# A change to a kernel

A Trainium2 kernel in Tile for eight cores. Each change is traced through the code before it is run; then its result is given, and at the end why.

## The inputs

From the reference program:

~~~python
kernel_name = 'mk_flamingo_gated_d1_seqx_r4_1186a5'
~~~

The reference program's inputs, by name, type and shape, before any split over the cores:

~~~text
x: bfloat16 [32, 256, 256]
ctx_2048: bfloat16 [32, 77, 512]
g_xattn: bfloat16 [1]
g_ffn: bfloat16 [1]
L0_xattn_Wq: bfloat16 [256, 1024]
L0_xattn_Wkv: bfloat16 [512, 2048]
L0_xattn_null_kv: bfloat16 [2, 64]
L0_xattn_Wout: bfloat16 [1024, 256]
L0_xattn_ln_scale: bfloat16 [256]
L0_xattn_ln_bias: bfloat16 [256]
L0_ffn_Wr: bfloat16 [256, 32]
L0_ffn_br: bfloat16 [32]
L0_ffn_Wg_s: bfloat16 [256, 128]
L0_ffn_bg_s: bfloat16 [128]
L0_ffn_Wu_s: bfloat16 [256, 128]
L0_ffn_bu_s: bfloat16 [128]
L0_ffn_Wd_s: bfloat16 [128, 256]
L0_ffn_bd_s: bfloat16 [256]
L0_ffn_Wg: bfloat16 [32, 256, 128]
L0_ffn_bg: bfloat16 [32, 128]
L0_ffn_Wu: bfloat16 [32, 256, 128]
L0_ffn_bu: bfloat16 [32, 128]
L0_ffn_Wd: bfloat16 [32, 128, 256]
L0_ffn_bd: bfloat16 [32, 256]
~~~

## The kernel

This version passes the check below.

~~~python
import concourse.bass as bass
import concourse.tile as tile
from concourse import mybir
from concourse.kernels.custom_comms.mesh import tile_mesh_allgather_device
BF = mybir.dt.bfloat16
F32 = mybir.dt.float32
ALU = mybir.AluOpType
ACTF = mybir.ActivationFunctionType
AX = mybir.AxisListType
def input_shard_spec():
    ax = ("core_a", "core_b", "hbm")
    return {"x": (ax, None, None), "ctx_2048": (ax, None, None)}
def kernel(tc, ins, outs):
    nc = tc.nc
    ins = {k: v[tuple(slice(None) for _ in v.shape)] for k, v in ins.items()}
    out = outs[0][:, :, :]
    NB, J = 4, 78
    with (
        tc.sbuf_pool(name="per", bufs=1) as per,
        tc.sbuf_pool(name="rot", bufs=2) as rot,
        tc.psum_pool(name="ps", bufs=1) as ps,
        tc.tile_pool(name="dr", bufs=1, space=bass.MemoryType.DRAM) as dr,
    ):
        NBUF = {"w": 3, "a": 2, "x": 1, "y0": 1, "y1": 1}
        rings = {"w": [0, ["w"]], "a": [0, ["a", "y0", "a", "y1", "x"]]}
        marks = set()
        def P(ring, shape, dt, name):
            r = rings[ring]
            tag = r[1][r[0] % len(r[1])]
            r[0] += 1
            return ps.tile(shape, dt, tag=tag, bufs=NBUF[tag], name=name)
        def W(shape, dt=F32, name="w"):
            return P("w", shape, dt, name)
        def A(shape, dt=F32, name="a"):
            return P("a", shape, dt, name)
        cx = per.tile([77, 4, 512], BF, tag="cx", name="cx")
        cv = ins["ctx_2048"].rearrange("b m c -> m b c")
        nc.sync.dma_start(out=cx[:, :, 0:256], in_=cv[:, :, 0:256])
        nc.sync.dma_start(out=cx[:, :, 256:512], in_=cv[:, :, 256:512])
        nkt = per.tile([128, 1], BF, name="nkt")
        nkd = ins["L0_xattn_null_kv"].rearrange("t (d o) -> t d o", o=1)
        nc.scalar.dma_start(out=nkt[0:64, :], in_=nkd[0])
        nc.scalar.dma_start(out=nkt[64:128, :], in_=nkd[0])
        xs = per.tile([128, 8, 256], BF, name="xs")
        xv = ins["x"].rearrange("b (s p) d -> p (b s) d", p=128)
        wkv = per.tile([128, 4, 2048], BF, tag="wkv", name="wkv")
        wkv_d = ins["L0_xattn_Wkv"].rearrange("(k p) f -> p k f", p=128)
        nc.sync.dma_start(out=wkv[:, :, 0:256], in_=wkv_d[:, :, 0:256])
        nc.sync.dma_start(out=xs[:, 0:2], in_=xv[:, 0:2])
        nc.sync.dma_start(out=wkv[:, :, 256:512], in_=wkv_d[:, :, 256:512])
        nc.sync.dma_start(out=wkv[:, :, 512:1024], in_=wkv_d[:, :, 512:1024])
        wq = per.tile([128, 2, 1024], BF, name="wq")
        nc.sync.dma_start(out=wq[:], in_=ins["L0_xattn_Wq"].rearrange("(k p) f -> p k f", p=128))
        V = per.tile([J, NB, 16, 65], BF, name="V")
        nc.gpsimd.memset(V[:, :, :, 64:65], 1.0)
        nvd = ins["L0_xattn_null_kv"][1:2, :].unsqueeze(1).to_broadcast([1, 64, 64])
        nc.sync.dma_start(out=wkv[:, :, 1024:1536], in_=wkv_d[:, :, 1024:1536])
        nc.sync.dma_start(out=wkv[:, :, 1536:2048], in_=wkv_d[:, :, 1536:2048])
        nc.sync.dma_start(out=V[77:78, :, :, 0:64].rearrange("p b h d -> p (b h) d"), in_=nvd)
        nc.sync.dma_start(out=xs[:, 2:8], in_=xv[:, 2:8])
        wo = per.tile([128, 8, 256], BF, name="wo")
        nc.sync.dma_start(out=wo[:], in_=ins["L0_xattn_Wout"].rearrange("(k p) f -> p k f", p=128))
        gg = per.tile([128, 2], BF, name="gg")
        nc.sync.dma_start(out=gg[:, 0:1], in_=ins["g_xattn"].unsqueeze(0).to_broadcast([128, 1]))
        nc.sync.dma_start(out=gg[:, 1:2], in_=ins["g_ffn"].unsqueeze(0).to_broadcast([128, 1]))
        lsb = per.tile([128, 2, 256], BF, name="lsb")
        nc.sync.dma_start(out=lsb[:, 0, :], in_=ins["L0_xattn_ln_scale"].unsqueeze(0).to_broadcast([128, 256]))
        nc.sync.dma_start(out=lsb[:, 1, :], in_=ins["L0_xattn_ln_bias"].unsqueeze(0).to_broadcast([128, 256]))
        brb = per.tile([128, 32], BF, name="brb")
        nc.sync.dma_start(out=brb[:], in_=ins["L0_ffn_br"].unsqueeze(0).to_broadcast([128, 32]))
        wr = per.tile([128, 2, 32], BF, name="wr")
        nc.sync.dma_start(out=wr[:], in_=ins["L0_ffn_Wr"].rearrange("(p k) e -> p k e", k=2))
        bias_n = per.tile([66, 128], BF, name="bias_n")
        nc.sync.dma_start(out=bias_n[0:32, :], in_=ins["L0_ffn_bg"])
        nc.sync.dma_start(out=bias_n[32:33, :], in_=ins["L0_ffn_bg_s"].unsqueeze(0))
        nc.sync.dma_start(out=bias_n[33:65, :], in_=ins["L0_ffn_bu"])
        nc.sync.dma_start(out=bias_n[65:66, :], in_=ins["L0_ffn_bu_s"].unsqueeze(0))
        wg = per.tile([128, 33, 2, 128], BF, name="wg")
        wu = per.tile([128, 33, 2, 128], BF, name="wu")
        wd = per.tile([128, 33, 256], BF, name="wd")
        nc.sync.dma_start(out=wg[:, 32], in_=ins["L0_ffn_Wg_s"].rearrange("(p k) i -> p k i", k=2))
        nc.sync.dma_start(out=wu[:, 32], in_=ins["L0_ffn_Wu_s"].rearrange("(p k) i -> p k i", k=2))
        nc.sync.dma_start(out=wd[:, 32], in_=ins["L0_ffn_Wd_s"])
        bda = per.tile([33, 256], BF, name="bda")
        nc.sync.dma_start(out=bda[0:32, :], in_=ins["L0_ffn_bd"])
        nc.sync.dma_start(out=bda[32:33, :], in_=ins["L0_ffn_bd_s"].unsqueeze(0))
        for s in range(0, 32, 8):
            nc.sync.dma_start(out=wg[:, s:s + 8], in_=ins["L0_ffn_Wg"][s:s + 8].rearrange("e (p k) i -> p e k i", k=2))
            nc.sync.dma_start(out=wu[:, s:s + 8], in_=ins["L0_ffn_Wu"][s:s + 8].rearrange("e (p k) i -> p e k i", k=2))
            nc.sync.dma_start(out=wd[:, s:s + 8], in_=ins["L0_ffn_Wd"][s:s + 8].rearrange("e i h -> i e h"))
        zero = per.tile([128, 512], BF, name="zero")
        nc.vector.memset(zero[:], 0.0)
        warm = W([128, 512], name="warm")
        for _ in range(8):
            nc.tensor.matmul(warm[:], lhsT=zero[:, 0:128], rhs=zero[:], start=True, stop=True)
        ident = per.tile([128, 128], BF, name="ident")
        nc.vector.memset(ident[:], 0.0)
        nc.gpsimd.affine_select(out=ident[:], in_=ident[:], compare_op=ALU.not_equal, fill=1.0,
                                base=0, pattern=[[-1, 128]], channel_multiplier=1)
        mhalf = per.tile([128, 2], F32, name="mhalf")
        nc.vector.memset(mhalf[:], -0.5)
        wT = per.tile([33, 1024], BF, name="wT")
        wdram = dr.tile([32, 1024], BF, name="wdram")
        xnT = per.tile([128, 2, 1024], BF, name="xnT")
        x1 = per.tile([128, 8, 256], F32, name="x1")
        cT = per.tile([128, 4, NB * 77], BF, name="cT")
        kT = per.tile([128, 8, NB, J], BF, name="kT")
        sel = per.tile([128, 8, J], BF, name="sel")
        mwide = per.tile([128, 8, 128], BF, name="mwide")
        bgu = per.tile([128, 66], F32, name="bgu")
        bgh = per.tile([128, 33], F32, name="bgh")
        tg = per.tile([128, 2], F32, name="tg")
        ls2 = per.tile([128, 256], F32, name="ls2")
        lb2 = per.tile([128, 256], F32, name="lb2")
        nc.vector.memset(sel[:], 0.0)
        nc.vector.memset(mwide[:], 0.0)
        nc.vector.memset(wT[32:33, :], 1.0)
        def const1():
            for base in (0, -64):
                nc.gpsimd.affine_select(out=sel[:], in_=sel[:], compare_op=ALU.not_equal, fill=-1.0,
                                        base=base, pattern=[[-1, 8], [0, J]], channel_multiplier=1)
        def const2():
            nc.scalar.activation(out=tg[:], in_=gg[:], func=ACTF.Tanh)
            nc.vector.tensor_scalar(out=ls2[:], in0=lsb[:, 0, :], scalar1=tg[:, 0:1], scalar2=None, op0=ALU.mult)
            nc.vector.tensor_scalar(out=lb2[:], in0=lsb[:, 1, :], scalar1=tg[:, 0:1], scalar2=None, op0=ALU.mult)
        def biasT():
            pb = A([128, 66], BF, name="pb")
            nc.tensor.transpose(out=pb[:], in_=bias_n[:], identity=ident[0:66, 0:66])
            nc.vector.tensor_copy(out=bgu[:], in_=pb[:])
            nc.vector.tensor_scalar(out=bgh[:], in0=pb[:, 0:33], scalar1=0.5, scalar2=None, op0=ALU.mult)
        pows = [None]
        def ln_stats(src, n, eps, tag):
            st = rot.tile([128, n, 6], F32, tag=tag + "st", name="st")
            mv = rot.tile([128, n, 2], F32, tag=tag + "mv", name="mv", bufs=4)
            rs = rot.tile([128, n], F32, tag=tag + "rs", name="rs", bufs=4)
            for i, s in enumerate(src):
                nc.vector.bn_stats(out=st[:, i, :], in_=s)
                nc.vector.bn_aggr(out=mv[:, i, :], in_=st[:, i, :])
            nc.gpsimd.tensor_scalar(out=rs[:], in0=mv[:, :, 1], scalar1=float(eps), scalar2=None, op0=ALU.add)
            pows[0] = nc.gpsimd.tensor_tensor(out=rs[:], in0=rs[:], in1=mhalf[:, 0:n], op=ALU.pow)
            return mv, rs
        def ln1_stats(b):
            mv, rs = ln_stats([xs[:, 2 * b + i, :] for i in range(2)], 2, 1e-5, "l1")
            xn = rot.tile([128, 2, 256], BF, tag="xn", name="xn")
            for i in range(2):
                nc.vector.tensor_scalar(out=xn[:, i, :], in0=xs[:, 2 * b + i, :], scalar1=mv[:, i, 0:1],
                                        scalar2=rs[:, i:i + 1], op0=ALU.subtract, op1=ALU.mult)
            xns[b] = xn
        xns = {}
        def ln1(b):
            xn = xns[b]
            pt = A([128, 2, 256], BF, name="pt")
            for i in range(2):
                for k in range(2):
                    nc.tensor.transpose(out=pt[:, k, i * 128:(i + 1) * 128], in_=xn[:, i, k * 128:(k + 1) * 128],
                                        identity=ident[:])
            nc.vector.tensor_copy(out=xnT[:, :, b * 256:(b + 1) * 256], in_=pt[:])
        def ctxT():
            nc.vector.tensor_copy(out=kT[:, :, :, 77], in_=nkt[:].unsqueeze(2).to_broadcast([128, 8, NB]))
            for kk in range(2):
                pc = W([128, 2, NB, 78], BF, name="pc")
                for k in range(2):
                    for b in range(NB):
                        c0 = (2 * kk + k) * 128
                        nc.tensor.transpose(out=pc[:, k, b, 0:77], in_=cx[:, b, c0:c0 + 128], identity=ident[0:77, 0:77])
                nc.scalar.copy(out=cT[:, 2 * kk:2 * kk + 2].rearrange("p k (b j) -> p (k b) j", j=77),
                               in_=pc[:, :, :, 0:77].rearrange("p k b j -> p (k b) j"))
        def kproj(m):
            pk = W([128, NB, 77], name="pk")
            for k in range(4):
                mm = nc.tensor.matmul(pk[:].rearrange("p b j -> p (b j)"), lhsT=wkv[:, k, m * 128:(m + 1) * 128],
                                 rhs=cT[:, k], start=k == 0, stop=k == 3)
            nc.scalar.copy(out=kT[:, m, :, 0:77], in_=pk[:])
            return mm
        def vproj0(hh):
            pv = W([77, 512], name="pv")
            for k in range(4):
                nc.tensor.matmul(pv[:], lhsT=cT[:, k, 0:77], rhs=wkv[:, k, 1024 + hh * 512:1024 + (hh + 1) * 512],
                                 start=k == 0, stop=k == 3)
            nc.scalar.copy(out=V[0:77, 0, hh * 8:(hh + 1) * 8, 0:64], in_=pv[:].rearrange("p (h d) -> p h d", h=8))
        def vproj(c, hh):
            r0, nr = c * 128, (128, 103)[c]
            pv = W([128, 512], name="pv")
            for k in range(4):
                nc.tensor.matmul(pv[0:nr, :], lhsT=cT[:, k, 77 + r0:77 + r0 + nr],
                                 rhs=wkv[:, k, 1024 + hh * 512:1024 + (hh + 1) * 512], start=k == 0, stop=k == 3)
            vs = rot.tile([128, 512], BF, tag="vs", name="vs")
            nc.scalar.copy(out=vs[0:nr, :], in_=pv[0:nr, :])
            for b in range(1, 4):
                lo, hi = max(r0, (b - 1) * 77), min(r0 + nr, b * 77)
                if lo < hi:
                    nc.sync.dma_start(out=V[lo - (b - 1) * 77:hi - (b - 1) * 77, b, hh * 8:(hh + 1) * 8, 0:64],
                                      in_=vs[lo - r0:hi - r0, :].rearrange("p (h d) -> p h d", h=8))
        qTs = {}
        def qproj(b, j):
            if j == 0:
                qTs[b] = rot.tile([128, 8, 256], BF, tag="qT", name="qT", bufs=3)
            pq = A([128, 2, 256], name="pq")
            for i in range(2):
                m = 2 * j + i
                for k in range(2):
                    nc.tensor.matmul(pq[:, i, :], lhsT=wq[:, k, m * 128:(m + 1) * 128],
                                     rhs=xnT[:, k, b * 256:(b + 1) * 256], start=k == 0, stop=k == 1)
            nc.scalar.mul(out=qTs[b][:, 2 * j:2 * j + 2, :], in_=pq[:], mul=0.125)
        def attn(b):
            for j in range(4):
                qproj(b, j)
                yield
            qT = qTs[b]
            mT = rot.tile([128, 256], BF, tag="mT", name="mT")
            for tt in range(2):
                t = 2 * b + tt
                for q in range(2):
                    ss = [A([128, 4, J], name="s%d" % o) for o in range(2)]
                    for i in range(4):
                        p = 4 * q + i
                        for o in range(2):
                            nc.tensor.matmul(ss[o][:, i, :], lhsT=qT[64 * o:64 * o + 64, p, tt * 128:(tt + 1) * 128],
                                             rhs=kT[64 * o:64 * o + 64, p, b, :], start=True, stop=True)
                    for o in range(2):
                        nc.vector.reduce_max(out=mwide[:, t, 64 * o + 4 * q:64 * o + 4 * q + 4], in_=ss[o][:], axis=AX.X)
                    yield
            pm = A([128, 256], BF, name="pm")
            for tt in range(2):
                nc.tensor.transpose(out=pm[:, tt * 128:(tt + 1) * 128], in_=mwide[:, 2 * b + tt, :], identity=ident[:])
            nc.vector.tensor_copy(out=mT[:], in_=pm[:])
            yield
            eT = rot.tile([J, 8, 2, 256], BF, tag="eT", name="eT")
            for q in range(4):
                ss = [A([J, 512], name="sT%d" % o) for o in range(2)]
                for i in range(2):
                    p = 2 * q + i
                    for o in range(2):
                        nc.tensor.matmul(ss[o][:, i * 256:(i + 1) * 256], lhsT=kT[64 * o:64 * o + 64, p, b, :],
                                         rhs=qT[64 * o:64 * o + 64, p, :], start=True, stop=False)
                    for o in range(2):
                        nc.tensor.matmul(ss[o][:, i * 256:(i + 1) * 256], lhsT=sel[64 * o:64 * o + 64, p, :],
                                         rhs=mT[64 * o:64 * o + 64, :], start=False, stop=True)
                for o in range(2):
                    act_chain(nc.scalar.activation, out=eT[:, 2 * q:2 * q + 2, o, :],
                              in_=ss[o][:].rearrange("p (i t) -> p i t", i=2), func=ACTF.Exp)
            marks.add(b)
            yield
            obs = []
            with tc.issue_after(pows[0].ins):
                for t in (2 * b, 2 * b + 1):
                    nc.gpsimd.tensor_tensor(out=x1[:, t, :], in0=xs[:, t, :], in1=lb2[:], op=ALU.add)
            for tt in range(2):
                ob = rot.tile([128, 16, 64], BF, tag="ob", name="ob")
                obs.append(ob)
                for h0, g in ((0, 6), (6, 6), (12, 4)):
                    po = A([128, g, 65], name="po")
                    for i in range(g):
                        h = h0 + i
                        nc.tensor.matmul(po[:, i, :], lhsT=eT[:, h // 2, h % 2, tt * 128:(tt + 1) * 128],
                                         rhs=V[:, b, h, :], start=True, stop=True)
                    rr = rot.tile([128, g], F32, tag="rr%d" % g, name="rr")
                    nc.vector.reciprocal(out=rr[:], in_=po[:, :, 64])
                    nc.vector.tensor_tensor(out=ob[:, h0:h0 + g, :], in0=po[:, :, 0:64],
                                            in1=rr[:].unsqueeze(2).to_broadcast([128, g, 64]), op=ALU.mult)
                    yield
            oTs = []
            for tt in range(2):
                pt = A([128, 8, 128], BF, name="pt2")
                obf = obs[tt][:].rearrange("p h d -> p (h d)")
                for k in range(8):
                    nc.tensor.transpose(out=pt[:, k, :], in_=obf[:, k * 128:(k + 1) * 128], identity=ident[:])
                oT = rot.tile([128, 8, 128], BF, tag="oT", name="oT")
                nc.scalar.copy(out=oT[:], in_=pt[:])
                oTs.append(oT)
                yield
            x2 = rot.tile([128, 2, 256], BF, tag="x2", name="x2")
            for tt in range(2):
                t = 2 * b + tt
                px = A([128, 256], name="px")
                for k in range(8):
                    nc.tensor.matmul(px[:], lhsT=oTs[tt][:, k, :], rhs=wo[:, k, :], start=k == 0, stop=k == 7)
                mv, rs = ln_stats([px[:]], 1, 1e-6, "lo")
                tmp = rot.tile([128, 256], F32, tag="tmp", name="tmp")
                nc.vector.scalar_tensor_tensor(out=tmp[:], in0=px[:], scalar=mv[:, 0, 0:1], in1=ls2[:],
                                               op0=ALU.subtract, op1=ALU.mult)
                nc.vector.scalar_tensor_tensor(out=x1[:, t, :], in0=tmp[:], scalar=rs[:, 0:1], in1=x1[:, t, :],
                                               op0=ALU.mult, op1=ALU.add)
                yield
            mv, rs = ln_stats([x1[:, 2 * b + i, :] for i in range(2)], 2, 1e-5, "l2")
            for tt in range(2):
                t = 2 * b + tt
                nc.vector.tensor_scalar(out=x2[:, tt, :], in0=x1[:, t, :], scalar1=mv[:, tt, 0:1], scalar2=rs[:, tt:tt + 1],
                                        op0=ALU.subtract, op1=ALU.mult)
            yield
            p2 = A([128, 2, 256], BF, name="p2")
            for tt in range(2):
                for k in range(2):
                    nc.tensor.transpose(out=p2[:, k, tt * 128:(tt + 1) * 128], in_=x2[:, tt, k::2], identity=ident[:])
            nc.vector.tensor_copy(out=x2T[:, :, b * 256:(b + 1) * 256], in_=p2[:])
            yield
            pl = A([128, 2, 32], name="pl")
            for tt in range(2):
                t = 2 * b + tt
                for k in range(2):
                    nc.tensor.matmul(pl[:, tt, :], lhsT=x2T[:, k, t * 128:(t + 1) * 128], rhs=wr[:, k, :],
                                     start=k == 0, stop=k == 1)
            lg = rot.tile([128, 2, 32], F32, tag="lg", name="lg")
            nc.vector.tensor_tensor(out=lg[:], in0=pl[:], in1=brb[:].unsqueeze(1).to_broadcast([128, 2, 32]), op=ALU.add)
            af = rot.tile([128, 2, 32], F32, tag="af", name="af")
            nc.scalar.activation(out=lg[:], in_=lg[:], func=ACTF.Tanh, scale=0.5)
            nc.vector.tensor_scalar(out=af[:], in0=lg[:], scalar1=0.5, scalar2=0.5, op0=ALU.mult, op1=ALU.add)
            m8 = rot.tile([128, 2, 8], F32, tag="m8", name="m8")
            rp = rot.tile([128, 2, 32], F32, tag="rp", name="rp")
            sm = rot.tile([128, 2], F32, tag="sm", name="sm")
            for tt in range(2):
                nc.vector.max(out=m8[:, tt, :], in_=af[:, tt, :])
                nc.vector.match_replace(out=rp[:, tt, :], in_to_replace=m8[:, tt, :], in_values=af[:, tt, :], imm_value=0.0)
            nc.vector.reduce_sum(out=sm[:], in_=m8[:], axis=AX.X)
            nc.vector.tensor_scalar(out=sm[:], in0=sm[:], scalar1=1e-9, scalar2=None, op0=ALU.add)
            nc.vector.reciprocal(out=sm[:], in_=sm[:])
            nc.vector.tensor_tensor(out=af[:], in0=af[:], in1=rp[:], op=ALU.subtract)
            wb = rot.tile([128, 2, 32], BF, tag="wb", name="wb")
            nc.vector.tensor_tensor(out=wb[:], in0=af[:], in1=sm[:].unsqueeze(2).to_broadcast([128, 2, 32]), op=ALU.mult)
            yield
            pw = A([32, 256], BF, name="pw")
            for tt in range(2):
                nc.tensor.transpose(out=pw[:, tt * 128:(tt + 1) * 128], in_=wb[:, tt, :], identity=ident[:])
            nc.vector.tensor_copy(out=wT[0:32, b * 256:(b + 1) * 256], in_=pw[:])
            nc.sync.dma_start(out=wdram[:, b * 256:(b + 1) * 256], in_=wT[0:32, b * 256:(b + 1) * 256])
            yield
        last_act = [None]
        def act_chain(f, **kw):
            if last_act[0] is None:
                r = f(**kw)
            else:
                with tc.issue_after(last_act[0]):
                    r = f(**kw)
            last_act[0] = r.ins
        def ffn(b0, nb):
            T, t0, nt = nb * 256, b0 * 256, nb * 2
            ys = [ps.tile([128, 2, 256], F32, tag="y%d" % i, bufs=1, name="y%d" % i) for i in range(nb)]
            order = [32] + list(range(32))
            def down(e, h, first):
                for t in range(nt):
                    nc.tensor.matmul(ys[t // 2][:, t % 2, :], lhsT=h[:, t * 128:(t + 1) * 128], rhs=wd[:, e, :],
                                     start=first and t % 2 == 0, stop=False, skip_group_check=True)
            pend = []
            for n, e in enumerate(order):
                if e < 32 and e % 4 == 0:
                    wbc = rot.tile([128, 4, 512], BF, tag="wbc", name="wbc", bufs=4)
                    nc.sync.dma_start(out=wbc[:, :, 0:T],
                                      in_=wdram[e:e + 4, t0:t0 + T].unsqueeze(0).to_broadcast([128, 4, T]))
                if nb == 1:
                    gu = W([128, 2, 256], name="gu")
                    g, u = gu[:, 0, :], gu[:, 1, :]
                else:
                    g, u = W([128, 512], name="g")[:], W([128, 512], name="u")[:]
                for w_, p_ in ((wg, g), (wu, u)):
                    for k in range(2):
                        nc.tensor.matmul(p_, lhsT=w_[:, e, k, :], rhs=x2T[:, k, t0:t0 + T],
                                         start=k == 0, stop=k == 1)
                gb = rot.tile([128, 512], BF, tag="gb", name="gb", bufs=3)
                h1 = rot.tile([128, 512], BF, tag="h1", name="h1", bufs=4)
                act_chain(nc.scalar.activation, out=gb[:, 0:T], in_=g, func=ACTF.Silu, bias=bgu[:, e:e + 1])
                nc.vector.scalar_tensor_tensor(out=h1[:, 0:T], in0=u, scalar=bgu[:, 33 + e:34 + e], in1=gb[:, 0:T],
                                               op0=ALU.add, op1=ALU.mult)
                if e < 32:
                    h = rot.tile([128, 512], BF, tag="h", name="h", bufs=5)
                    eng = nc.gpsimd if n % 2 == 0 else nc.vector
                    eng.tensor_tensor(out=h[:, 0:T], in0=h1[:, 0:T], in1=wbc[:, e % 4, 0:T], op=ALU.mult)
                else:
                    h = h1
                pend.append((e, h, n == 0))
                if len(pend) > 3:
                    down(*pend.pop(0))
                yield
            for q in pend:
                down(*q)
            for t in range(nt):
                nc.tensor.matmul(ys[t // 2][:, t % 2, :], lhsT=wT[:, t0 + t * 128:t0 + (t + 1) * 128],
                                 rhs=bda[:], start=False, stop=t % 2 == 1, skip_group_check=True)
            of = rot.tile([128, 4, 256], BF, tag="of", name="of")
            for t in range(nt):
                nc.vector.scalar_tensor_tensor(out=of[:, t, :], in0=ys[t // 2][:, t % 2, :], scalar=tg[:, 1:2],
                                               in1=x1[:, 2 * b0 + t, :], op0=ALU.mult, op1=ALU.add)
            ev = per.tile([128, 8, nt * 256], BF, tag="wkv", name="ev")
            tile_mesh_allgather_device(tc, ev[:], of[:, 0:nt].rearrange("p t d -> p (t d)"), "R P F -> S P R F",
                                       replica_groups=[list(range(8))])
            ov = out.rearrange("(r c) (s p) d -> r p c s d", r=8, p=128)
            for r in range(8):
                nc.sync.dma_start(out=ov[r, :, b0:b0 + nb].rearrange("p c s d -> p (c s) d"),
                                  in_=ev[:, r].rearrange("p (t d) -> p t d", t=nt))
            yield
        def ffn_last(b):
            t0 = b * 256
            ys = [ps.tile([128, 256], F32, tag="y%d" % i, bufs=1, name="yl%d" % i) for i in range(2)]
            hs = rot.tile([128, 256], BF, tag="hs", name="hs", bufs=1)
            hk = [rot.tile([128, 16, 256], BF, tag="eT", name="hk") for _ in range(2)]
            order = [32] + list(range(32))
            def hsel(e):
                return hs[:] if e == 32 else hk[e // 16][:, e % 16, :]
            def down(e, t):
                nc.tensor.matmul(ys[t][:], lhsT=hsel(e)[:, t * 128:(t + 1) * 128], rhs=wd[:, e, :],
                                 start=e == 32, stop=False)
            def finish(t):
                nc.tensor.matmul(ys[t][:], lhsT=wT[:, t0 + t * 128:t0 + (t + 1) * 128], rhs=bda[:], start=False, stop=True)
                of = rot.tile([128, 256], BF, tag="ofl", name="ofl")
                nc.vector.scalar_tensor_tensor(out=of[:], in0=ys[t][:], scalar=tg[:, 1:2], in1=x1[:, 2 * b + t, :],
                                               op0=ALU.mult, op1=ALU.add)
                ev = rot.tile([128, 8, 256], BF, tag="qT", name="evl", bufs=3)
                tile_mesh_allgather_device(tc, ev[:], of[:], "R P F -> S P R F", replica_groups=[list(range(8))])
                ov = out.rearrange("(r c) (s p) d -> c s p r d", r=8, p=128)
                for r in range(0, 8, 2):
                    nc.sync.dma_start(out=ov[b, t, :, r:r + 2], in_=ev[:, r:r + 2])
            pend = []
            for n, e in enumerate(order):
                if e < 32 and e % 4 == 0:
                    wbc = rot.tile([128, 4, 512], BF, tag="wbc", name="wbc", bufs=4)
                    nc.sync.dma_start(out=wbc[:, :, 0:256],
                                      in_=wdram[e:e + 4, t0:t0 + 256].unsqueeze(0).to_broadcast([128, 4, 256]))
                gu = W([128, 2, 256], name="gu")
                for i, w_ in enumerate((wg, wu)):
                    for k in range(2):
                        nc.tensor.matmul(gu[:, i, :], lhsT=w_[:, e, k, :], rhs=x2T[:, k, t0:t0 + 256],
                                         start=k == 0, stop=k == 1)
                gb = rot.tile([128, 512], BF, tag="gb", name="gb", bufs=3)
                act_chain(nc.scalar.activation, out=gb[:, 0:256], in_=gu[:, 0, :], func=ACTF.Silu, bias=bgu[:, e:e + 1])
                h1 = hs if e == 32 else rot.tile([128, 512], BF, tag="h1", name="h1", bufs=4)
                nc.vector.scalar_tensor_tensor(out=h1[:, 0:256], in0=gu[:, 1, :], scalar=bgu[:, 33 + e:34 + e],
                                               in1=gb[:, 0:256], op0=ALU.add, op1=ALU.mult)
                if e < 32:
                    eng = nc.gpsimd if e % 2 == 1 and e < 30 else nc.vector
                    eng.tensor_tensor(out=hsel(e), in0=h1[:, 0:256], in1=wbc[:, e % 4, 0:256], op=ALU.mult)
                pend.append(e)
                if len(pend) > 4:
                    down(pend.pop(0), 0)
                yield
            for e in pend:
                down(e, 0)
            finish(0)
            yield
            for e in order:
                down(e, 1)
            finish(1)
            yield
        def seq(*gens):
            for g in gens:
                yield from g
        def call(f, *a):
            f(*a)
            yield
        def merge(a, b, na, nb_):
            live = [a, b]
            while live:
                for g, n in ((a, na), (b, nb_)):
                    if g in live:
                        for _ in range(n):
                            if next(g, "end") == "end":
                                live.remove(g)
                                break
        def hp(g, off):
            while True:
                with tc.high_priority(off):
                    if next(g, "end") == "end":
                        return
                yield
        def zipped(a, b, na, nb_):
            while True:
                for _ in range(na):
                    if next(a, "end") == "end":
                        return
                take(b, nb_)
        def take(g, n):
            for _ in range(n):
                if next(g, "end") == "end":
                    return
        ctxT()
        kproj(0)
        kproj(1)
        ln1_stats(0)
        const1()
        for m in range(2, 8):
            mm = kproj(m)
            if m == 5:
                with tc.issue_after(mm.ins):
                    ln1(0)
        x2T = per.tile([128, 2, 1024], BF, tag="cx", name="x2T")
        a0, a1, a2, a3 = attn(0), attn(1), attn(2), attn(3)
        fill = seq(call(vproj0, 0), call(ln1_stats, 1), call(vproj0, 1), call(const2), call(ln1, 1), call(vproj, 0, 0),
                   call(ln1_stats, 2), call(vproj, 0, 1), call(ln1, 2), call(biasT), call(ln1_stats, 3),
                   call(vproj, 1, 0), call(vproj, 1, 1), call(ln1, 3))
        take(a0, 4)
        r1 = seq(fill, a1)
        zipped(hp(a0, 150), r1, 1, 1)
        while 1 not in marks:
            take(r1, 1)
        rings["a"] = [0, ["a", "a", "x"]]
        rings["w"] = [0, ["w", "w", "w", "y1"]]
        merge(ffn(0, 1), hp(seq(r1, a2), 150), 3, 4)
        rings["a"] = [0, ["a"]]
        rings["w"] = [0, ["w", "w", "w", "x"]]
        f12 = ffn(1, 2)
        zipped(hp(a3, 150), f12, 1, 1)
        take(f12, 99)
        rings["w"] = [0, ["w", "a", "w", "x", "a", "w"]]
        take(ffn_last(3), 99)
~~~

## The check

Each version is built for the chip and then run in the instruction-level simulator with its race detector on. The run must end, and the outputs must be finite and agree with the reference within bounds. A version can fail by a data race, a semaphore race, a deadlock, NaN or inf, wrong values, a read of memory that it has not written, or a refusal by the build. The simulator fills memory that was never written with NaN and refuses most reads of bytes that still belong to an earlier tile. Tile gives a tile its slot at its first write; tiles of one tag take their slots in the order in which the code first writes them, while other ready work may be reordered; a deadlock over slots is found when the kernel is built. The race detector takes semaphore waits and drains, with what follows from them, as order. Queue order serves between TensorE's matmuls and transposes, except in the row-tile case below; on another engine it does not order a compute instruction's write after an earlier compute instruction's read, whatever the distance. It also counts as data races, when nothing orders them, two engines on one PSUM bank and 32-partition quadrant, reads included; two matmuls from different row tiles of one tiling mode into one bank and quadrant; and two Pool instructions in which different Q7 cores both read or both write the same 16 partitions, the cores being counted from each operand's start partition. A wait on an engine's compute instruction covers its earlier compute instructions. Most reads of SBUF or PSUM bytes last written under another tensor's name are refused, padding included.

## Change 1, to the kernel above

~~~diff
--- before.py
+++ after.py
@@ -21,6 +21,15 @@
         tc.psum_pool(name="ps", bufs=1) as ps,
         tc.tile_pool(name="dr", bufs=1, space=bass.MemoryType.DRAM) as dr,
     ):
+        pel = [None]
+        def MM(*a, **k):
+            r = nc.tensor.matmul(*a, **k)
+            pel[0] = r.ins
+            return r
+        def TR(**k):
+            r = nc.tensor.transpose(**k)
+            pel[0] = r.ins
+            return r
         NBUF = {"w": 3, "a": 2, "x": 1, "y0": 1, "y1": 1}
         rings = {"w": [0, ["w"]], "a": [0, ["a", "y0", "a", "y1", "x"]]}
         marks = set()
@@ -92,7 +101,7 @@
         nc.vector.memset(zero[:], 0.0)
         warm = W([128, 512], name="warm")
         for _ in range(8):
-            nc.tensor.matmul(warm[:], lhsT=zero[:, 0:128], rhs=zero[:], start=True, stop=True)
+            MM(warm[:], lhsT=zero[:, 0:128], rhs=zero[:], start=True, stop=True)
         ident = per.tile([128, 128], BF, name="ident")
         nc.vector.memset(ident[:], 0.0)
         nc.gpsimd.affine_select(out=ident[:], in_=ident[:], compare_op=ALU.not_equal, fill=1.0,
@@ -125,7 +134,7 @@
             nc.vector.tensor_scalar(out=lb2[:], in0=lsb[:, 1, :], scalar1=tg[:, 0:1], scalar2=None, op0=ALU.mult)
         def biasT():
             pb = A([128, 66], BF, name="pb")
-            nc.tensor.transpose(out=pb[:], in_=bias_n[:], identity=ident[0:66, 0:66])
+            TR(out=pb[:], in_=bias_n[:], identity=ident[0:66, 0:66])
             nc.vector.tensor_copy(out=bgu[:], in_=pb[:])
             nc.vector.tensor_scalar(out=bgh[:], in0=pb[:, 0:33], scalar1=0.5, scalar2=None, op0=ALU.mult)
         pows = [None]
@@ -152,7 +161,7 @@
             pt = A([128, 2, 256], BF, name="pt")
             for i in range(2):
                 for k in range(2):
-                    nc.tensor.transpose(out=pt[:, k, i * 128:(i + 1) * 128], in_=xn[:, i, k * 128:(k + 1) * 128],
+                    TR(out=pt[:, k, i * 128:(i + 1) * 128], in_=xn[:, i, k * 128:(k + 1) * 128],
                                         identity=ident[:])
             nc.vector.tensor_copy(out=xnT[:, :, b * 256:(b + 1) * 256], in_=pt[:])
         def ctxT():
@@ -162,27 +171,27 @@
                 for k in range(2):
                     for b in range(NB):
                         c0 = (2 * kk + k) * 128
-                        nc.tensor.transpose(out=pc[:, k, b, 0:77], in_=cx[:, b, c0:c0 + 128], identity=ident[0:77, 0:77])
+                        TR(out=pc[:, k, b, 0:77], in_=cx[:, b, c0:c0 + 128], identity=ident[0:77, 0:77])
                 nc.scalar.copy(out=cT[:, 2 * kk:2 * kk + 2].rearrange("p k (b j) -> p (k b) j", j=77),
                                in_=pc[:, :, :, 0:77].rearrange("p k b j -> p (k b) j"))
         def kproj(m):
             pk = W([128, NB, 77], name="pk")
             for k in range(4):
-                mm = nc.tensor.matmul(pk[:].rearrange("p b j -> p (b j)"), lhsT=wkv[:, k, m * 128:(m + 1) * 128],
+                mm = MM(pk[:].rearrange("p b j -> p (b j)"), lhsT=wkv[:, k, m * 128:(m + 1) * 128],
                                  rhs=cT[:, k], start=k == 0, stop=k == 3)
             nc.scalar.copy(out=kT[:, m, :, 0:77], in_=pk[:])
             return mm
         def vproj0(hh):
             pv = W([77, 512], name="pv")
             for k in range(4):
-                nc.tensor.matmul(pv[:], lhsT=cT[:, k, 0:77], rhs=wkv[:, k, 1024 + hh * 512:1024 + (hh + 1) * 512],
+                MM(pv[:], lhsT=cT[:, k, 0:77], rhs=wkv[:, k, 1024 + hh * 512:1024 + (hh + 1) * 512],
                                  start=k == 0, stop=k == 3)
             nc.scalar.copy(out=V[0:77, 0, hh * 8:(hh + 1) * 8, 0:64], in_=pv[:].rearrange("p (h d) -> p h d", h=8))
         def vproj(c, hh):
             r0, nr = c * 128, (128, 103)[c]
             pv = W([128, 512], name="pv")
             for k in range(4):
-                nc.tensor.matmul(pv[0:nr, :], lhsT=cT[:, k, 77 + r0:77 + r0 + nr],
+                MM(pv[0:nr, :], lhsT=cT[:, k, 77 + r0:77 + r0 + nr],
                                  rhs=wkv[:, k, 1024 + hh * 512:1024 + (hh + 1) * 512], start=k == 0, stop=k == 3)
             vs = rot.tile([128, 512], BF, tag="vs", name="vs")
             nc.scalar.copy(out=vs[0:nr, :], in_=pv[0:nr, :])
@@ -199,7 +208,7 @@
             for i in range(2):
                 m = 2 * j + i
                 for k in range(2):
-                    nc.tensor.matmul(pq[:, i, :], lhsT=wq[:, k, m * 128:(m + 1) * 128],
+                    MM(pq[:, i, :], lhsT=wq[:, k, m * 128:(m + 1) * 128],
                                      rhs=xnT[:, k, b * 256:(b + 1) * 256], start=k == 0, stop=k == 1)
             nc.scalar.mul(out=qTs[b][:, 2 * j:2 * j + 2, :], in_=pq[:], mul=0.125)
         def attn(b):
@@ -215,14 +224,14 @@
                     for i in range(4):
                         p = 4 * q + i
                         for o in range(2):
-                            nc.tensor.matmul(ss[o][:, i, :], lhsT=qT[64 * o:64 * o + 64, p, tt * 128:(tt + 1) * 128],
+                            MM(ss[o][:, i, :], lhsT=qT[64 * o:64 * o + 64, p, tt * 128:(tt + 1) * 128],
                                              rhs=kT[64 * o:64 * o + 64, p, b, :], start=True, stop=True)
                     for o in range(2):
                         nc.vector.reduce_max(out=mwide[:, t, 64 * o + 4 * q:64 * o + 4 * q + 4], in_=ss[o][:], axis=AX.X)
                     yield
             pm = A([128, 256], BF, name="pm")
             for tt in range(2):
-                nc.tensor.transpose(out=pm[:, tt * 128:(tt + 1) * 128], in_=mwide[:, 2 * b + tt, :], identity=ident[:])
+                TR(out=pm[:, tt * 128:(tt + 1) * 128], in_=mwide[:, 2 * b + tt, :], identity=ident[:])
             nc.vector.tensor_copy(out=mT[:], in_=pm[:])
             yield
             eT = rot.tile([J, 8, 2, 256], BF, tag="eT", name="eT")
@@ -231,10 +240,10 @@
                 for i in range(2):
                     p = 2 * q + i
                     for o in range(2):
-                        nc.tensor.matmul(ss[o][:, i * 256:(i + 1) * 256], lhsT=kT[64 * o:64 * o + 64, p, b, :],
+                        MM(ss[o][:, i * 256:(i + 1) * 256], lhsT=kT[64 * o:64 * o + 64, p, b, :],
                                          rhs=qT[64 * o:64 * o + 64, p, :], start=True, stop=False)
                     for o in range(2):
-                        nc.tensor.matmul(ss[o][:, i * 256:(i + 1) * 256], lhsT=sel[64 * o:64 * o + 64, p, :],
+                        MM(ss[o][:, i * 256:(i + 1) * 256], lhsT=sel[64 * o:64 * o + 64, p, :],
                                          rhs=mT[64 * o:64 * o + 64, :], start=False, stop=True)
                 for o in range(2):
                     act_chain(nc.scalar.activation, out=eT[:, 2 * q:2 * q + 2, o, :],
@@ -252,7 +261,7 @@
                     po = A([128, g, 65], name="po")
                     for i in range(g):
                         h = h0 + i
-                        nc.tensor.matmul(po[:, i, :], lhsT=eT[:, h // 2, h % 2, tt * 128:(tt + 1) * 128],
+                        MM(po[:, i, :], lhsT=eT[:, h // 2, h % 2, tt * 128:(tt + 1) * 128],
                                          rhs=V[:, b, h, :], start=True, stop=True)
                     rr = rot.tile([128, g], F32, tag="rr%d" % g, name="rr")
                     nc.vector.reciprocal(out=rr[:], in_=po[:, :, 64])
@@ -264,7 +273,7 @@
                 pt = A([128, 8, 128], BF, name="pt2")
                 obf = obs[tt][:].rearrange("p h d -> p (h d)")
                 for k in range(8):
-                    nc.tensor.transpose(out=pt[:, k, :], in_=obf[:, k * 128:(k + 1) * 128], identity=ident[:])
+                    TR(out=pt[:, k, :], in_=obf[:, k * 128:(k + 1) * 128], identity=ident[:])
                 oT = rot.tile([128, 8, 128], BF, tag="oT", name="oT")
                 nc.scalar.copy(out=oT[:], in_=pt[:])
                 oTs.append(oT)
@@ -274,7 +283,7 @@
                 t = 2 * b + tt
                 px = A([128, 256], name="px")
                 for k in range(8):
-                    nc.tensor.matmul(px[:], lhsT=oTs[tt][:, k, :], rhs=wo[:, k, :], start=k == 0, stop=k == 7)
+                    MM(px[:], lhsT=oTs[tt][:, k, :], rhs=wo[:, k, :], start=k == 0, stop=k == 7)
                 mv, rs = ln_stats([px[:]], 1, 1e-6, "lo")
                 tmp = rot.tile([128, 256], F32, tag="tmp", name="tmp")
                 nc.vector.scalar_tensor_tensor(out=tmp[:], in0=px[:], scalar=mv[:, 0, 0:1], in1=ls2[:],
@@ -291,14 +300,14 @@
             p2 = A([128, 2, 256], BF, name="p2")
             for tt in range(2):
                 for k in range(2):
-                    nc.tensor.transpose(out=p2[:, k, tt * 128:(tt + 1) * 128], in_=x2[:, tt, k::2], identity=ident[:])
+                    TR(out=p2[:, k, tt * 128:(tt + 1) * 128], in_=x2[:, tt, k::2], identity=ident[:])
             nc.vector.tensor_copy(out=x2T[:, :, b * 256:(b + 1) * 256], in_=p2[:])
             yield
             pl = A([128, 2, 32], name="pl")
             for tt in range(2):
                 t = 2 * b + tt
                 for k in range(2):
-                    nc.tensor.matmul(pl[:, tt, :], lhsT=x2T[:, k, t * 128:(t + 1) * 128], rhs=wr[:, k, :],
+                    MM(pl[:, tt, :], lhsT=x2T[:, k, t * 128:(t + 1) * 128], rhs=wr[:, k, :],
                                      start=k == 0, stop=k == 1)
             lg = rot.tile([128, 2, 32], F32, tag="lg", name="lg")
             nc.vector.tensor_tensor(out=lg[:], in0=pl[:], in1=brb[:].unsqueeze(1).to_broadcast([128, 2, 32]), op=ALU.add)
@@ -320,7 +329,7 @@
             yield
             pw = A([32, 256], BF, name="pw")
             for tt in range(2):
-                nc.tensor.transpose(out=pw[:, tt * 128:(tt + 1) * 128], in_=wb[:, tt, :], identity=ident[:])
+                TR(out=pw[:, tt * 128:(tt + 1) * 128], in_=wb[:, tt, :], identity=ident[:])
             nc.vector.tensor_copy(out=wT[0:32, b * 256:(b + 1) * 256], in_=pw[:])
             nc.sync.dma_start(out=wdram[:, b * 256:(b + 1) * 256], in_=wT[0:32, b * 256:(b + 1) * 256])
             yield
@@ -338,7 +347,7 @@
             order = [32] + list(range(32))
             def down(e, h, first):
                 for t in range(nt):
-                    nc.tensor.matmul(ys[t // 2][:, t % 2, :], lhsT=h[:, t * 128:(t + 1) * 128], rhs=wd[:, e, :],
+                    MM(ys[t // 2][:, t % 2, :], lhsT=h[:, t * 128:(t + 1) * 128], rhs=wd[:, e, :],
                                      start=first and t % 2 == 0, stop=False, skip_group_check=True)
             pend = []
             for n, e in enumerate(order):
@@ -353,7 +362,7 @@
                     g, u = W([128, 512], name="g")[:], W([128, 512], name="u")[:]
                 for w_, p_ in ((wg, g), (wu, u)):
                     for k in range(2):
-                        nc.tensor.matmul(p_, lhsT=w_[:, e, k, :], rhs=x2T[:, k, t0:t0 + T],
+                        MM(p_, lhsT=w_[:, e, k, :], rhs=x2T[:, k, t0:t0 + T],
                                          start=k == 0, stop=k == 1)
                 gb = rot.tile([128, 512], BF, tag="gb", name="gb", bufs=3)
                 h1 = rot.tile([128, 512], BF, tag="h1", name="h1", bufs=4)
@@ -373,7 +382,7 @@
             for q in pend:
                 down(*q)
             for t in range(nt):
-                nc.tensor.matmul(ys[t // 2][:, t % 2, :], lhsT=wT[:, t0 + t * 128:t0 + (t + 1) * 128],
+                MM(ys[t // 2][:, t % 2, :], lhsT=wT[:, t0 + t * 128:t0 + (t + 1) * 128],
                                  rhs=bda[:], start=False, stop=t % 2 == 1, skip_group_check=True)
             of = rot.tile([128, 4, 256], BF, tag="of", name="of")
             for t in range(nt):
@@ -396,10 +405,10 @@
             def hsel(e):
                 return hs[:] if e == 32 else hk[e // 16][:, e % 16, :]
             def down(e, t):
-                nc.tensor.matmul(ys[t][:], lhsT=hsel(e)[:, t * 128:(t + 1) * 128], rhs=wd[:, e, :],
+                MM(ys[t][:], lhsT=hsel(e)[:, t * 128:(t + 1) * 128], rhs=wd[:, e, :],
                                  start=e == 32, stop=False)
             def finish(t):
-                nc.tensor.matmul(ys[t][:], lhsT=wT[:, t0 + t * 128:t0 + (t + 1) * 128], rhs=bda[:], start=False, stop=True)
+                MM(ys[t][:], lhsT=wT[:, t0 + t * 128:t0 + (t + 1) * 128], rhs=bda[:], start=False, stop=True)
                 of = rot.tile([128, 256], BF, tag="ofl", name="ofl")
                 nc.vector.scalar_tensor_tensor(out=of[:], in0=ys[t][:], scalar=tg[:, 1:2], in1=x1[:, 2 * b + t, :],
                                                op0=ALU.mult, op1=ALU.add)
@@ -417,7 +426,7 @@
                 gu = W([128, 2, 256], name="gu")
                 for i, w_ in enumerate((wg, wu)):
                     for k in range(2):
-                        nc.tensor.matmul(gu[:, i, :], lhsT=w_[:, e, k, :], rhs=x2T[:, k, t0:t0 + 256],
+                        MM(gu[:, i, :], lhsT=w_[:, e, k, :], rhs=x2T[:, k, t0:t0 + 256],
                                          start=k == 0, stop=k == 1)
                 gb = rot.tile([128, 512], BF, tag="gb", name="gb", bufs=3)
                 act_chain(nc.scalar.activation, out=gb[:, 0:256], in_=gu[:, 0, :], func=ACTF.Silu, bias=bgu[:, e:e + 1])
@@ -482,14 +491,32 @@
                     ln1(0)
         x2T = per.tile([128, 2, 1024], BF, tag="cx", name="x2T")
         a0, a1, a2, a3 = attn(0), attn(1), attn(2), attn(3)
-        fill = seq(call(vproj0, 0), call(ln1_stats, 1), call(vproj0, 1), call(const2), call(ln1, 1), call(vproj, 0, 0),
-                   call(ln1_stats, 2), call(vproj, 0, 1), call(ln1, 2), call(biasT), call(ln1_stats, 3),
-                   call(vproj, 1, 0), call(vproj, 1, 1), call(ln1, 3))
         take(a0, 4)
-        r1 = seq(fill, a1)
-        zipped(hp(a0, 150), r1, 1, 1)
+        h0, h1 = hp(a0, 150), a1
+        fill = [call(vproj0, 0), call(vproj0, 1), call(ln1_stats, 1), call(const2), call(ln1, 1), call(vproj, 0, 0),
+                call(vproj, 0, 1)]
+        for f in fill:
+            take(h0, 1)
+            take(f, 1)
+        for _ in range(4):
+            take(h0, 1)
+            take(h1, 1)
+        take(call(biasT), 1)
+        for _ in range(4):
+            take(h0, 1)
+            take(h1, 1)
+        take(call(vproj, 1, 0), 1)
+        take(h0, 1)
+        take(h1, 1)
+        take(call(vproj, 1, 1), 1)
+        r1 = seq(h1, call(ln1_stats, 2), call(ln1, 2), call(ln1_stats, 3), call(ln1, 3))
         while 1 not in marks:
             take(r1, 1)
+        take(h0, 1)
+        take(r1, 1)
+        take(h0, 1)
+        take(r1, 1)
+        take(h0, 9)
         rings["a"] = [0, ["a", "a", "x"]]
         rings["w"] = [0, ["w", "w", "w", "y1"]]
         merge(ffn(0, 1), hp(seq(r1, a2), 150), 3, 4)
~~~

### Trace

1. The diff in order.
 - `pel`, `MM` and `TR` are added. They forward to `nc.tensor.matmul` and `nc.tensor.transpose`, store `r.ins` and return `r`.
 - Every matmul or transpose call site from `warm` to `ffn_last` becomes `MM` or `TR`. Shapes, flags and operands are unchanged.
 - The last hunk replaces `fill`, `r1` and `zipped(hp(a0,150), r1, 1, 1)` with a hand-written order of `h0` (attn 0), `h1` (attn 1), `vproj`, `const2`, `biasT` and the `ln1` calls. It touches the trace order of PSUM ring "a" (`a,y0,a,y1,x`), ring "w", and the rot tags `ob`, `oT`, `eT`, `xn`, `x2`, `vs`, `qT`.

2. Wrappers: do the arguments survive? Every `TR` call uses only `out=`, `in_=`, `identity=`, which fits `**k`. `MM` takes the output positionally and the rest by keyword. `kproj` still returns `mm`, and `mm.ins` is used as before. `TR` needs a returned object with `.ins`; the engine page says a transpose is a matmul in transpose mode, and matmul's result carries `.ins` already, but the transpose builder's own return is not printed. `pel[0]` is never read, so no edge is added.

3. Names. The new kernel-level `h0, h1` and `f` could collide with inner ones. `attn` assigns `h0` in its own `for`, `ffn` and `ffn_last` assign `h1` locally, and `call` and `act_chain` take `f` as a parameter. All stay local.

4. Step count of `attn`: 4 qproj, 4 scores, 1 `pm`, 1 exp with `marks.add(b)`, 6 `po`, 2 `pt2`, 2 `px`, then `x2`, `p2`, `pl`, `pw`: 24 yields. `take(a0, 4)` uses four and leaves 20 for `h0`.
 - Fill loop, 7 trips: `h0` does scores 1 to 4, `pm`, exp, and the first `po`.
 - First group of 4: `h0` does `po` 2 to 5; `h1` does `qproj(1,0..3)`.
 - Second group of 4: `h0` does `po` 6, `pt2` twice, `px` for tt=0; `h1` does its four score steps.
 - Then `h0` does `px` for tt=1 and `h1` does `pm`.
 - `while 1 not in marks`: one step of `r1` runs exp of b=1 and sets the mark.
 - Then `h0` `x2`, `r1` `po` 1, `h0` `p2`, `r1` `po` 2, and `take(h0, 9)` runs `pl`, `pw` and ends. 7+4+4+1+2+2 = 20, which agrees.

5. Is each value written, in trace order, before its first read?
 - First `po` of b=0 is in trip 7. `vproj0(0)` and `vproj0(1)` are in trips 1 and 2 and cover `V[0:77, 0]`, heads 0 to 7 and 8 to 15. Row 77 comes from the `nvd` DMA and column 64 from the memset.
 - That step also reads `lb2`; `const2` is in trip 4. `ls2` is read later, at `px`.
 - `qproj(1,0)` reads `xnT[:, :, 256:512]`. `ln1_stats(1)` is trip 3 and `ln1(1)` trip 5, so it exists.
 - First `po` of b=1 reads `V[:,1]`. `vproj(0,0)` and `vproj(0,1)`, trips 6 and 7, have rows 0 to 127 after the offset 77, so b=1 gets lo=0, hi=77: all of it.
 - b=2 needs 51 rows from c=0 (77 to 128) and 26 from c=1; b=3 needs all 77 from c=1 (154 to 231). Both `vproj(1, hh)` calls run before the merge.
 - `qproj(2,·)` reads `xnT` for b=2. `r1` ends in `ln1_stats(2)`, `ln1(2)`, `ln1_stats(3)`, `ln1(3)`, and `seq(r1, a2)` starts `a2` only after that. Batch 3 follows.
 - `ffn(0,1)` reads `bgu`, written by `biasT` before, and `wdram[:, 0:256]`, written at `pw` of b=0, which `take(h0, 9)` has traced. `x2T` of b=0 comes from `p2`.
 No read comes before its writer.

6. Could slots deadlock? The condition would be a tag whose next tile is first written while an older tile, still to be read later in the code, fills the slot, where that read cannot be reordered ahead of the write.
 - Ring "a" tiles (`pq`, `s0/s1`, `pm`, `sT`, `po`, `pt`, `pt2`, `px`, `p2`, `pl`, `pw`, `pb`) are written and read within one step, so the interleaving never leaves one pending. At most two are held at a time; neighbours in the five-entry ring never demand more than "a"'s two slots.
 - `ob`, 2 slots: b=0's pair is last read at `pt2` (group two); b=1's first is written after the mark. `oT`: b=0's pair is read by `px` before b=1 reaches `pt2`.
 - `eT`, 2 slots: b=0 and b=1; b=2 starts after attn(1) has ended. `qT` has 3. `xn`: one written and read at a time. `x2` of b=0 is read at `p2`, before b=1 writes its own.
 - `ev` takes tag `wkv` with one slot: the last `wkv` readers, `vproj(1,1)`, are traced before the merge. `x2T` takes `cx`, last read in `ctxT`.
 - `y0` for `ys` is first written inside the merge, after the ring reset drops `y0` from ring "a"; "y1" is then only in ring "w".
 Every release lies earlier in the code than the write that needs it, so the earliest unscheduled instruction can always go.

7. Do `issue_after` edges close a loop? For b=0 the Pool adds into `x1` follow the pow of `ln1_stats(1)`, earlier in the code. For b=1 they follow the l2 pow of b=0 in `h0`'s `x2` step, just before. That pow waits on b=0 values only. `act_chain` links Exp to Exp to Silu in trace order. All edges point backwards.

8. PSUM hazards. `ss[0]` and `ss[1]` come from row tiles 0 and 64 but are separate tiles, hence separate banks. Within `sT`, could the i=1 `start=True` overtake the `sel` matmul of i=0, which waits for `mT`, and clear its bits (the Trainium skill's PSUM page: `first_mm` clears the whole bank)? Same-bank accesses of one tile are tracked and kept in traced order, and TensorE writes land in issue order. Closed. Bank sharing between engines goes through tile dependencies, unchanged.

9. Pool additions: none new; all Pool operands start at partition 0. Capacity: no new tag or size, PSUM stays 3+2+1+1+1 = 8 banks.

10. Weighing. Nothing found fails. The riskiest new access is the b=1 `po` read of `V[:, 1]`, moved nearer to `vproj(0, hh)`; trips 6 and 7 of `for f in fill` write it first and Tile tracks the DMA. The small remaining doubt is the `.ins` of the transpose result. The forecast is a pass.

Verdict before the run: it passes the check (chance of passing: 88 in 100).

### Result

The version passed the check.

## Why change 1 passed

A near version read memory that it had not written, or went out of bounds:

~~~text
concourse.bass_interp.WorkerFailure: Worker process crashed during simulation: 1 (exit code 1), 2 (exit code 1), 3 (exit code 1), 4 (exit code 1), 5 (exit code 1), 6 (exit code 1), 7 (exit code 1), 8 (exit code 1)
Worker 1 raised RuntimeError: Attempt to read data for sbuf tensor lb2_193 (id: 36) accessed memory that's uninitialized
(The other workers' errors are in this exception's `raised`, and on stderr.)
~~~

From that version to this one:

~~~diff
--- before.py
+++ after.py
@@ -494,6 +494,6 @@
         take(a0, 4)
         h0, h1 = hp(a0, 150), a1
-        fill = [call(vproj0, 0), call(vproj0, 1), call(ln1_stats, 1), call(ln1, 1), call(vproj, 0, 0),
-                call(vproj, 0, 1), call(const2)]
+        fill = [call(vproj0, 0), call(vproj0, 1), call(ln1_stats, 1), call(const2), call(ln1, 1), call(vproj, 0, 0),
+                call(vproj, 0, 1)]
         for f in fill:
             take(h0, 1)
~~~

The place where the order could most easily have broken is the `x1` add in `attn`, which reads `in1=lb2[:]`. `lb2` is written only by `const2`.

After `take(a0, 4)`, `h0` spends trips 1 to 4 of `for f in fill` on scores, trip 5 on `pm` and trip 6 on the exponentials. In trip 7 it emits the adds and the first `po`. Each trip runs `take(h0, 1)` before `take(f, 1)`, so whatever `h0` reads in trip 7 must be written by a call from trip 6 or earlier. Here `call(const2)` is fourth, three trips ahead, and Tile makes the add wait for the `lb2` write.

The near version put `call(const2)` seventh. Its trip 7 emitted the add first and `const2` after it, so the read preceded its only writer. The message names `lb2_193` as "uninitialized". Moving `call(const2)` is the only difference between the two lists.

The rule comes from the message and the check: a version can fail by a read of memory not yet written, as the near version did at this add's read of `lb2`. That Tile follows the code's order of accesses comes from the code and its dependency tracking.

The other early reads also follow their writers. `vproj0` in trips 1 and 2 fills `V[0:77, 0]`, and `ln1(1)` in trip 5 precedes `qproj(1, 0)`.

On a chip. No chip run of this version is shown, and a pass in the simulator leaves that open.

The trace in hindsight. The forecast was right. Steps 4 and 5 decided it: the count placing the first `po` of batch 0 in trip 7, and "That step also reads `lb2`; `const2` is in trip 4". Recounted, 24 yields less 4 leave 20 for `h0`, and 7+4+4+1+2+2 is 20. Step 10 chose the `V[:, 1]` read as the riskiest access. The near version's run shows `lb2` as the access that actually broke, although step 5 had closed it. Step 2 left open whether a transpose returns an object with `.ins`, which no printed line showed; the pass settles that it does, since `TR` reads it on every call.

To carry over. When generator steps are interleaved by hand, count which step of each generator holds the first read of a constant, and check that its writer is emitted in an earlier trip, minding which of the two `take` calls comes first within a trip.
